# A change to a kernel

A Trainium2 kernel in raw Bass. Each change is traced through the code before it is run; then its result is given, and at the end why.

## The inputs

The reference program's inputs, by name, type and shape:

~~~text
x: float32 [3125, 64]
src: int32 [53125]
dst: int32 [53125]
edge_attr_16: float32 [53125, 16]
L0_gnn_W1: float32 [64, 64]
L0_gnn_b1: float32 [64]
L0_gnn_W2: float32 [64, 64]
L0_gnn_b2: float32 [64]
L0_gnn_gamma: float32 [64]
L0_gnn_beta: float32 [64]
L1_gnn_W1: float32 [64, 256]
L1_gnn_b1: float32 [256]
L1_gnn_W2: float32 [256, 256]
L1_gnn_b2: float32 [256]
L1_gnn_W3: float32 [256, 64]
L1_gnn_b3: float32 [64]
L2_gnn_enc_W: float32 [64, 64]
L2_gnn_enc_b: float32 [64]
L2_gnn_msg_W1: float32 [3, 144, 64]
L2_gnn_msg_b1: float32 [3, 64]
L2_gnn_msg_W2: float32 [3, 64, 64]
L2_gnn_msg_b2: float32 [3, 64]
L2_gnn_gru_Wih: float32 [3, 64, 192]
L2_gnn_gru_Whh: float32 [3, 64, 192]
L2_gnn_gru_bih: float32 [3, 192]
L2_gnn_gru_bhh: float32 [3, 192]
L2_gnn_ro_W1: float32 [64, 64]
L2_gnn_ro_b1: float32 [64]
L2_gnn_ro_W2: float32 [64, 64]
L2_gnn_ro_b2: float32 [64]
L3_gnn_W1: float32 [64, 64]
L3_gnn_a_src1: float32 [64]
L3_gnn_a_dst1: float32 [64]
L3_gnn_b1: float32 [64]
L3_gnn_W2: float32 [64, 64]
L3_gnn_a_src2: float32 [64]
L3_gnn_a_dst2: float32 [64]
L3_gnn_b2: float32 [64]
~~~

## The kernel

This version passes the check below. Parts that the changes do not touch are left out, as marked.

~~~python
from contextlib import ExitStack
import concourse.bass as bass
from concourse import mybir
F32 = mybir.dt.float32
I32 = mybir.dt.int32
I16 = mybir.dt.int16
BF16 = mybir.dt.bfloat16
ALU = mybir.AluOpType
ACT = mybir.ActivationFunctionType
AX = mybir.AxisListType
P = 128
N, E, D = 3125, 53125, 64
NT = -(-N // P)
NP = NT * P
COLS, GROUPS = 8, 4
SPAN = COLS * GROUPS
L = -(-E // P)
L = -(-L // SPAN) * SPAN
EP = P * L
NG = L // COLS
TRIPS = L // SPAN
RING, QRING, ERING = 8, 4, 4
W = D + 1
WG = D + 2
HID = 256
EF = 16
CH = 512
NC = -(-NP // CH)
# ... lines 29 to 31 left out
NLAYER = 3
# ... lines 33 to 53 left out
    return not any(u in name for u in UNFILLED)
# ... lines 55 to 61 left out
for _name, _c in ORDER:
    if is_filled(_name):
        _count["P"] += 1
        FILLED_AT[_name, _c] = _count["P"]
# ... lines 66 to 74 stand in the diff
        out, n = [], 0
        for h in sorted(set(self.hot), reverse=True):
            js = [j for j in range(GROUPS) if self.hot[j] == h]
            out.append((h, js, n))
            n += h * len(js)
# ... lines 80 to 87 stand in the diff
BANKS_BEFORE = [sum(w.banks for w in PASSES[:k]) * TRIPS for k in range(len(PASSES) + 1)]
GATHERED = []
_seen = [0] * RING
for _k in range(len(PASSES)):
    for _g in range(NG):
# ... lines 93 to 100 stand in the diff
    return (k * NG + g) // RING
# ... lines 102 to 105 left out
class Chain:
    def __init__(self, eng, sem):
        self.eng, self.sem, self.n = eng, sem, 0
    def link(self, ins):
        ins.then_inc(self.sem, 1)
        self.n += 1
        self.eng.wait_ge(self.sem, self.n)
# ... lines 113 to 116 left out
def build(nc, a, out):
    with ExitStack() as ctx:
        ctx.enter_context(nc.allow_non_contiguous_dma(reason="a few columns of one value per partition"))
        def sb(name, shape, dt=F32):
            return ctx.enter_context(nc.sbuf_tensor(name, shape, dt))
        def sem(name):
            return ctx.enter_context(nc.semaphore(name))
        def dram(name, shape, dt=F32):
            return nc.dram_tensor(name, shape, dt, kind="Internal").ap()
        tab = [dram(f"tab{k}", (NP, WG if k >= 5 else D)) for k in range(7)]
        qtab = [dram(f"qtab{l}", (NP, D)) for l in range(NLAYER)]
        adtab = [dram(f"adtab{l}", (NP, 2)) for l in range(2)]
        q_at_start = dram("q_at_start", (EP, D))
        ad_at_start = dram("ad_at_start", (EP, 2))
# ... lines 131 to 136 stand in the diff
        FM = [big[:, PLACE[k] * NP:(PLACE[k] + 1) * NP] for k in range(8)]
        spans = sb("spans", [P, NP])
        src_i = sb("src_i", [P, L], I32)
        dst_f = sb("dst_f", [P, L + 1])
        same = sb("same", [P, L])
        pen = sb("pen", [P, L])
        running_max = sb("running_max", [P, L + 1])
        ad_e = sb("ad_e", [P, L, 2])
        xN = sb("xN", [P, NT, D])
        yN = sb("yN", [P, NT, W])
# ... lines 147 to 153 stand in the diff
        zero_row = sb("zero_row", [P, WG])
        opener = sb("opener", [P, 256 + 3 * WG], BF16)
        q_row = sb("q_row", [P, NLAYER, D])
        ad_row = sb("ad_row", [P, 2, 2])
        ident = sb("ident", [P, P])
        ones = sb("ones", [P, 1])
        node_i = sb("node_i", [P, NT], I32)
        node_f = sb("node_f", [P, NT])
        edge_row = sb("edge_row", [P, NT])
        count = sb("count", [P, NT])
        first = sb("first", [P, NT])
# ... lines 165 to 175 left out
        tail = sb("tail", [P, 2])
# ... lines 177 to 186 left out
        pair = sb("pair", [P, 2, 2, COLS])
# ... lines 188 to 203 left out
        c1 = sb("c1", [P, 4])
# ... lines 205 to 211 stand in the diff
        w_n = sb("w_n", [P, NLAYER, P])
        b_z, b_r = sb("b_z", [P, NLAYER, 2]), sb("b_r", [P, NLAYER, 2])
        b_n = sb("b_n", [P, NLAYER, 2])
        ro1, ro2, c_ro = sb("ro1", [P, D]), sb("ro2", [D, D]), sb("c_ro", [D, 2])
        gw = sb("gw", [D, 2, D])
# ... lines 217 to 230 stand in the diff
        dst_tail = ad_e[:].rearrange("p l o -> p (l o)")[:, 0:14].bitcast(I32)
        ps = ctx.enter_context(nc.psum_tensor("ps", [P, 8, 512], F32))
        src_in, edges_in, x_in, weights_in = sem("src_in"), sem("edges_in"), sem("x_in"), sem("weights_in")
        hot_src_in, hot_src_made, hot_src_out = sem("hot_src_in"), sem("hot_src_made"), sem("hot_src_out")
        consts_made = sem("consts_made")
        zero_made, zeros_out = sem("zero_made"), sem("zeros_out")
        rows_ready, rows_in, rows_used = sem("rows_ready"), sem("rows_in"), sem("rows_used")
        first_ready, first_out, first_in = sem("first_ready"), sem("first_out"), sem("first_in")
        prep_done = sem("prep_done")
        pens_ready, pens_turned = sem("pens_ready"), sem("pens_turned")
        lasts_ready, lasts_turned = sem("lasts_ready"), sem("lasts_turned")
        filled, done_a, done_v = sem("filled"), sem("done_a"), sem("done_v")
        vchain = sem("vchain")
# ... lines 244 to 249 stand in the diff
        q_in = [sem(f"q_in{s}") for s in range(QRING)]
        ef_in = [sem(f"ef_in{s}") for s in range(ERING)]
        edge_product, edge_added = sem("edge_product"), sem("edge_added")
        edge_summed, clipped = sem("edge_summed"), sem("clipped")
        summed = sem("summed")
        gap_ready, weighted = sem("gap_ready"), sem("weighted")
        sums_in = [sem(f"sums_in{c}") for c in range(NC)]
        table_out, qtable_out = sem("table_out"), sem("qtable_out")
        q_scattered, q_row_in = sem("q_scattered"), sem("q_row_in")
# ... lines 259 to 265 left out
        OPEN = 8
        def done(name, c):
            return (done_a if WHO[name] == "A" else done_v), DONE_AT[name, c]
        src_d, dst_d, x_d, ef_d = a["src"], a["dst"], a["x"], a["edge_attr_16"]
        FILL = lambda name, c: (filled, FILLED_AT[name, c])
        STATE = FM[1][D:P]
        pq = FM[6].rearrange("p (t d) -> p t d", t=NT)
        def chunk_of(table, c):
            return table.rearrange("(t p) d -> p t d", p=P)[:, tiles(c).start:tiles(c).stop]
        def chunk(x, c, width=D):
            return x[:, tiles(c).start:tiles(c).stop, 0:width]
        def rows_of(k, g):
            return ringG[:, slot_of(k, g), 0:COLS * PASSES[k].width]
# ... lines 279 to 286 stand in the diff
        ad_g = ad_at_start.rearrange("(p l) d -> p (l d)", p=P)
        wih, whh = (a[f"L2_gnn_gru_W{n}"].rearrange("l k n -> k l n") for n in ("ih", "hh"))
        bih, bhh = (a[f"L2_gnn_gru_b{n}"].rearrange("l (g d) -> d l g", g=3) for n in ("ih", "hh"))
        weight_loads = [
# ... lines 291 to 297 left out
            (c13[:], a["L1_gnn_b3"].unsqueeze(1)),
# ... lines 299 to 306 stand in the diff
            (w_rz[D:P, :, 0:D], whh[:, :, D:2 * D]), (w_rz[D:P, :, D:P], whh[:, :, 0:D]),
            (w_n[0:D, :, 0:D], wih[:, :, 2 * D:]), (w_n[D:P, :, D:P], whh[:, :, 2 * D:]),
            (b_r[D:P, :, 0], bih[:, :, 0]), (b_r[D:P, :, 1], bhh[:, :, 0]),
            (b_z[0:D, :, 0], bih[:, :, 1]), (b_z[0:D, :, 1], bhh[:, :, 1]),
            (b_n[D:P, :, 0], bih[:, :, 2]), (b_n[D:P, :, 1], bhh[:, :, 2]),
            (ro1[D:P], a["L2_gnn_ro_W1"]), (ro2[:], a["L2_gnn_ro_W2"]),
# ... lines 313 to 324 stand in the diff
            sp.dma_start(src_i[:], src_d).then_inc(src_in, 16)
            for n in range(len(HOT_SETS)):
                sp.dma_start(hot_stage[n][:], a[f"hot_src{n}"]).then_inc(hot_src_in, 16)
            sp.dma_start(dst_i, dst_d[:, 0:L - 14]).then_inc(edges_in, 16)
            sp.dma_start(dst_tail, dst_d[:, L - 14:L]).then_inc(edges_in, 16)
            sp.dma_start(beside_i[1:P, 0:1], dst_d[0:P - 1, L - 1:L]).then_inc(edges_in, 16)
# ... lines 331 to 334 left out
            def load_sources(k, i):
# ... lines 336 to 349 stand in the diff
                    sp.wait_ge(edge_summed, l * NG + g - QRING + 2)
                sp.dma_start(ringQ[:, g % QRING, :], q_g[:, g * COLS * D:(g + 1) * COLS * D]
                             ).then_inc(q_in[g % QRING], 16)
            def store_sums(k, g):
                w = PASSES[k].width
                sp.wait_ge(summed, k * NG + g + 1)
                sp.dma_start((sums_g if w == D else sums_wg)[:, g * COLS * w:(g + 1) * COLS * w], rows_of(k, g)
                             ).then_inc(slot_open[slot_of(k, g)], 16)
            def trip(k, i, l=None):
                if i == 0:
                    load_sources(k, 2)
                if i + 3 < TRIPS:
                    load_sources(k, i + 3)
                for j in range(GROUPS):
                    g = i * GROUPS + j
                    if l is not None:
                        if g + ERING < NG:
                            load_edges(l, g + ERING)
                        if g + QRING - 1 < NG and g:
                            load_starts(l, g + QRING - 1)
                    store_sums(k, g)
# ... lines 371 to 381 stand in the diff
            sp.wait_ge(first_out, 32)
            sp.dma_start(nxt[:], first_d[1:NP + 1].rearrange("(t p) o -> p (t o)", p=P)).then_inc(first_in, 16)
# ... lines 384 to 397 stand in the diff
                    load_edges(l, g)
                for c in range(NC):
                    sp.wait_ge(*done(f"pq{l}", c))
                    sp.dma_start(chunk_of(tab[2 + l], c), chunk(pq, c)).then_inc(table_out, 16)
                    sp.dma_start(chunk_of(qtab[l], c), chunk(pq, c, 2 * D)[:, :, D:]).then_inc(qtable_out, 16)
                sp.wait_ge(q_scattered, 16 * NT * (l + 1))
# ... lines 404 to 427 left out
        def _(pool):
# ... lines 429 to 483 left out
            for l in range(2):
# ... lines 485 to 490 left out
                pool.wait_ge(adtab_out, 16 * NC * (l + 1))
# ... lines 492 to 495 left out
        def _(act):
            def evict(k, i):
# ... lines 498 to 508 stand in the diff
                act.wait_ge(edge_summed, l * NG + g + 1)
                nc.scalar.activation(rows_of(2 + l, g), rows_of(2 + l, g), ACT.Relu).then_inc(clipped, 1)
            def weigh(l, g):
                act.wait_ge(gap_ready, l * NG + g + 1)
                nc.scalar.activation(expo[:, g % 2], pair[:, g % 2], ACT.Exp).then_inc(weighted, 1)
                act.wait_ge(weighted, (l * NG + g) * (COLS + 2) + 1)
                rows = rows_of(5 + l, g).rearrange("p (u d) -> p u d", d=WG)
                at = g * COLS + 1
                nc.scalar.copy(rows[:, :, 0], running_max[:, at:at + COLS]).then_inc(weighted, 1)
                for u in range(COLS):
# ... lines 519 to 524 stand in the diff
                        g = i * GROUPS + j
                        if k == 0:
                            zero_starts(g)
                        elif 2 <= k < 5:
# ... lines 529 to 536 stand in the diff
# ... lines 537 to 541 left out
            def bank(c, lo=0, hi=D):
# ... lines 543 to 612 left out
        def _(v):
# ... lines 614 to 635 left out
            def start_piece(k, i, q):
                way, m = PASSES[k], k * TRIPS + i
                if q == 0:
                    v.wait_ge(src_hot_in[m % 2], 16 * (m // 2 + 1))
                if i == 0:
                    if q == 0 and k:
                        v.wait_ge(bank_done, BANKS_BEFORE[k])
                elif q < len(TILES) - 1:
                    v.wait_ge(hot_used, (len(TILES) - 1) * (m - 1) + q + 1)
# ... lines 645 to 655 stand in the diff
                    start_piece(k, i, q)
                    for x in range(len(TILES[q])):
                        make_tile(k, i, q, x)
            def take_products(k, i):
                way, m, first_g = PASSES[k], k * TRIPS + i, i * GROUPS
                part, w, s0 = parts_of(way), way.width, slot_of(k, first_g)
                v.wait_ge(evicted, OPEN + BANKS_BEFORE[k] + (i + 1) * way.banks)
                link(v.tensor_tensor(part[:, :, 1], part[:, :, 1], part[:, :, 2], ALU.add))
                if stores_before(k, first_g):
# ... lines 665 to 671 stand in the diff
                v.sem_inc(parts_used, 1)
# ... lines 673 to 680 left out
            def pooled_trip(k, i):
                take_products(k, i)
                ahead = i + 2 if i + 2 < TRIPS else None
                for j in range(GROUPS):
                    g = i * GROUPS + j
                    s = slot_of(k, g)
                    rows = rows_of(k, g)
                    v.wait_ge(gathered[s], 16 * GATHERED[k * NG + g])
                    for u in range(COLS):
                        if u == 0:
                            if g:
                                v.wait_ge(summed, k * NG + g)
                        else:
                            v.wait_ge(vchain, row_done)
                        ins = running(k, g, u, rows, before_of(k, g))
                        if u < COLS - 1:
                            row_done = chain.mark(ins)
                        else:
                            ins.then_inc(summed, 1)
                        if ahead is not None:
                            if u == 1:
                                start_piece(k, ahead, j)
                            if u:
                                make_tile(k, ahead, j, u - 1)
            def message_trip(l, i):
# ... lines 706 to 708 left out
                for j in range(GROUPS):
                    g = i * GROUPS + j
                    s = slot_of(k, g)
                    rows, q = rows_of(k, g), ringQ[:, g % QRING, :]
# ... lines 713 to 724 stand in the diff
                        if x < COLS and after is not None:
# ... lines 726 to 818 left out
            def message_table(l):
                def go(c):
                    v.wait_ge(*FILL(f"pq{l}", c))
                    return v.tensor_tensor(chunk(pq, c, P), banked(c, P), b_pq[:, l, :].unsqueeze(1).to_broadcast(
# ... lines 823 to 828 stand in the diff
# ... lines 829 to 831 left out
            link(v.memset(running_max[:, 0:1], -BIG))
# ... lines 833 to 838 stand in the diff
            v.wait_ge(edges_in, 6 * 16)
            link(v.tensor_copy(dst_f[:, 0:L - 14], dst_i))
# ... lines 841 to 843 left out
            link(v.tensor_copy(tail[:], tail_i[:]))
# ... lines 845 to 881 stand in the diff
            link(v.tensor_scalar(no_edge[:], has[:], BIG, -BIG, ALU.mult, ALU.add))
            link(v.tensor_scalar(tmp[:], nxt[:], -1.0 - EP, None, ALU.add))
            link(v.tensor_tensor(tmp[:], tmp[:], has[:], ALU.mult))
            link(v.tensor_scalar(tmp[:], tmp[:], float(EP), None, ALU.add))
            link(v.tensor_copy(end_i[:], tmp[:]))
# ... lines 887 to 899 stand in the diff
# ... lines 900 to 922 left out
            v.tensor_tensor(bn[:, 7:8], c0[:, 3:4], bn[:, 6:7], ALU.subtract).then_inc(bn_scale_ready, 1)
            run_wave("gin0_end", {"l0_back": back("l0_back"), "l0_norm": norm("l0", xN)})
            split_table(1, xN[:])
            make_unit(1, 0)
# ... lines 927 to 932 stand in the diff
# ... lines 933 to 1041 left out
        def _(pe):
# ... lines 1043 to 1070 left out
            def product(pairs, rows=D):
                def go(c):
                    n = cols(c)
                    for q, (wt, x) in enumerate(pairs):
                        mm = pe.matmul(ps[0:rows, c, 0:n.stop - n.start], wt, x[:, n], start=(q == 0),
# ... lines 1076 to 1078 left out
            def node_product(x, wt, width):
                def go(c):
                    for j, t in enumerate(tiles(c)):
                        mm = pe.matmul(ps[:, c, j * P:j * P + width], x[:, t * P:(t + 1) * P], wt, start=True,
# ... lines 1083 to 1155 stand in the diff
                "l1_w1a": product([(w11[:, 0:P], FM[0][0:D])], P), "l1_w1b": product([(w11[:, P:HID], FM[0][0:D])], P),
# ... lines 1157 to 1159 left out
                "l2_T": turn(xN), "enc": product([(enc_w[:], FM[0][0:D])], P),
# ... lines 1161 to 1166 stand in the diff
                        f"agg{l}": product([(w_m2[:, l, :], FM[0][0:W])]),
# ... lines 1168 to 1171 left out
                if l < NLAYER - 1:
                    work[f"pq{l + 1}"] = node_product(STATE, w_pq[D:P, l + 1, :], 2 * D)
                run_wave(f"gru{l}", work)
# ... lines 1175 to 1183 stand in the diff
                pe.transpose(ps[:, 7, 0:1], car_row[:, 1, :], ones[0:1, :]).then_inc(carries_turned, 1)
# ... lines 1185 to 1200 left out
    for n, hot in enumerate(HOT_SETS):
# ... lines 1202 to 1211 left out
~~~

## The check

Each version is built for the chip and then run in the instruction-level simulator with its race detector on. The run must end, and the outputs must be finite and agree with the reference within bounds. A version can fail by a data race, a semaphore race, a deadlock, NaN or inf, wrong values, a read of memory that it has not written, or a refusal by the build. The simulator fills memory that was never written with NaN and refuses most reads of bytes that still belong to an earlier tile. The race detector takes semaphore waits and drains, with what follows from them, as order. Queue order serves between TensorE's matmuls and transposes, except in the row-tile case below; on another engine it does not order a compute instruction's write after an earlier compute instruction's read, whatever the distance. It also counts as data races, when nothing orders them, two engines on one PSUM bank and 32-partition quadrant, reads included; two matmuls from different row tiles of one tiling mode into one bank and quadrant; and two Pool instructions in which different Q7 cores both read or both write the same 16 partitions, the cores being counted from each operand's start partition. A wait on an engine's compute instruction covers its earlier compute instructions. Most reads of SBUF or PSUM bytes last written under another tensor's name are refused, padding included.

## Change 1, to the kernel above

~~~diff
--- before.py
+++ after.py
@@ -66,9 +66,13 @@
     _count[WHO[_name]] += 1
     DONE_AT[_name, _c] = _count[WHO[_name]]
 class Pass:
-    def __init__(self, k, hot, width=D):
-        self.k, self.hot, self.width, self.u = k, hot, width, sum(hot)
+    def __init__(self, k, hot, width=D, lent=(0, 0, 0, 0)):
+        self.k, self.hot, self.width, self.u, self.lent = k, hot, width, sum(hot), lent
         self.banks = -(-self.u // 2)
+    def mine(self, q):
+        return TILES[q][:len(TILES[q]) - self.lent[q]]
+    def theirs(self, q):
+        return TILES[q][len(TILES[q]) - self.lent[q]:]
     def cold(self, j):
         return COLS - self.hot[j]
     def places(self):
@@ -80,8 +84,10 @@
         return out
     def columns(self):
         return [j * COLS + COLS - h + x for h, js, _ in self.places() for j in js for x in range(h)]
-GIN_HOT, MSG_HOT, GAT_HOT = (3, 2, 3, 2), (2, 2, 2, 2), (3, 2, 3, 2)
-PASSES = ([Pass(k, GIN_HOT) for k in range(2)] + [Pass(2 + l, MSG_HOT) for l in range(NLAYER)]
+TILES = [range(0, 7), range(7, 13), range(13, 19), range(19, NT)]
+FIRST_HOT, GIN_HOT, MSG_HOT, GAT_HOT = (3, 2, 3, 2), (3, 3, 3, 2), (3, 2, 3, 2), (3, 3, 3, 2)
+LENT = (2, 2, 1, 1)
+PASSES = ([Pass(0, FIRST_HOT), Pass(1, GIN_HOT)] + [Pass(2 + l, MSG_HOT, lent=LENT) for l in range(NLAYER)]
           + [Pass(5 + l, GAT_HOT, WG) for l in range(2)])
 HOT_SETS = sorted({way.hot for way in PASSES}, reverse=True)
 UMAX = max(way.u for way in PASSES)
@@ -93,8 +99,13 @@
         _s = (_k * NG + _g) % RING
         _seen[_s] += PASSES[_k].cold(_g % GROUPS)
         GATHERED.append(_seen[_s])
-TILES = [range(0, 7), range(7, 13), range(13, 19), range(19, NT)]
-AHEAD = 2
+AHEAD = 3
+EDGE_OPEN, EBANK = 1, 5
+COMBOS = [(0, 0), (0, 1), (0, 2), (1, 0), (1, 1), (1, 2), (2, 0), (2, 1)]
+EIGHTH = L * EF // 8
+FAR = 3
+COUNTED = [range(n * 5, n * 5 + 5) for n in range(5)]
+FIRST_AT = 9
 def slot_of(k, g):
     return (k * NG + g) % RING
 def stores_before(k, g):
@@ -131,6 +142,7 @@
         sums = dram("sums", (EP + 1, D))
         sums_w = dram("sums_w", (EP + 1, WG))
         first_d = dram("first_d", (NP + 1, 1))
+        ef_mix = dram("ef_mix", (len(COMBOS) * EF, L * P), BF16)
         hot_src = [dram(f"hot_src{n}", (TRIPS, sum(hot) * P), I16) for n, hot in enumerate(HOT_SETS)]
         big = sb("big", [P, 8 * NP])
         PLACE = {0: 0, 2: 1, 3: 2, 4: 3, 5: 4, 7: 5, 6: 6, 1: 7}
@@ -147,7 +159,7 @@
         gN = sb("gN", [P, NT, WG])
         ringG = sb("ringG", [P, RING, COLS * WG])
         ringQ = sb("ringQ", [P, QRING, COLS * D])
-        ringE = sb("ringE", [64, ERING // 2, COLS * P])
+        ringE = sb("ringE", [P, ERING, COLS * P], BF16)
         src_hot_b = sb("src_hot_b", [P, UMAX * P], I16)
         hot_stage = [sb(f"hot_stage{n}", [P, TRIPS * sum(hot)], I32) for n, hot in enumerate(HOT_SETS)]
         hot_stage_h = [sb(f"hot_stage_h{n}", [P, TRIPS * sum(hot)], I16) for n, hot in enumerate(HOT_SETS)]
@@ -205,7 +217,10 @@
         c13 = sb("c13", [D, 1])
         enc_w, enc_b = sb("enc_w", [D, P]), sb("enc_b", [P, 1])
         w_pq = sb("w_pq", [P, NLAYER, 2 * D])
-        w_e = sb("w_e", [64, NLAYER, D])
+        w_e = sb("w_e", [P, NLAYER * D])
+        w_e_parts = sb("w_e_parts", [P, 3, NLAYER * D], BF16)
+        w_e_mix = sb("w_e_mix", [P, NLAYER * D], BF16)
+        node_minus = sb("node_minus", [P, NT])
         b_pq = sb("b_pq", [P, NLAYER, 2 * D])
         w_m2 = sb("w_m2", [W, NLAYER, D])
         w_rz = sb("w_rz", [P, NLAYER, P])
@@ -217,14 +232,26 @@
         g_src, g_dst, g_b = sb("g_src", [P, 2, D]), sb("g_dst", [P, 2, D]), sb("g_b", [P, 2, D])
         def split_of(way):
             return FM[7].bitcast(BF16)[:, 0:NT * 3 * way.width].rearrange("p (t j) -> p t j", t=NT)
+        beyond = big[:, 6 * NP:8 * NP]
         def hot_of(way):
-            return big[:, 0:5 * NP].bitcast(BF16)[:, 0:NT * way.u * P].rearrange("p (t e) -> p t e", t=NT)
-        def beside_hot(way):
-            return FM[5] if 2 <= way.k < 5 else ringQ[:].rearrange("p s n -> p (s n)")
+            size = way.u * P
+            fit = min(NT, 5 * NP * 2 // size)
+            near = big[:, 0:5 * NP].bitcast(BF16)[:, 0:fit * size].rearrange("p (t e) -> p t e", t=fit)
+            far = beyond.bitcast(BF16)[:, 0:FAR * size].rearrange("p (t e) -> p t e", t=FAR)
+            return [near[:, t] if t < fit else far[:, t - fit] for t in range(NT)]
         def parts_of(way):
-            return beside_hot(way)[:, 0:way.u * 3 * way.width].rearrange("p (u k d) -> p u k d", k=3, d=way.width)
+            if way.k == 0:
+                home = ringQ[:].rearrange("p s n -> p (s n)")
+            elif 2 <= way.k < 5:
+                home = FM[6]
+            else:
+                home = beyond[:, FAR * UMAX * P // 2:]
+            return home[:, 0:way.u * 3 * way.width].rearrange("p (u k d) -> p u k d", k=3, d=way.width)
         def rest_of(way):
-            return beside_hot(way)[:, 0:NT * way.width].rearrange("p (t d) -> p t d", d=way.width)
+            home = yN[:].rearrange("p t d -> p (t d)") if 2 <= way.k < 5 else ringQ[:].rearrange("p s n -> p (s n)")
+            return home[:, 0:NT * way.width].rearrange("p (t d) -> p t d", d=way.width)
+        ef_raw = [ringQ[:].rearrange("p s n -> p (s n)")[:, n * EIGHTH:(n + 1) * EIGHTH] for n in range(2)]
+        ef_parts = ringE[:].rearrange("p s n -> p (s n)")[:, 0:3 * EIGHTH].rearrange("p (k n) -> p k n", k=3)
         src_hot = [FM[7][:, 2496:2496 + UMAX * P // 2].bitcast(I16), src_hot_b[:]]
         zeros = gN[:].rearrange("p t d -> p (t d)")[:, 0:2 * L]
         dst_i = gN[:].rearrange("p t d -> p (t d)")[:, 2 * L:3 * L - 14].bitcast(I32)
@@ -244,6 +271,9 @@
         split_ready = sem("split_ready")
         src_hot_in = [sem(f"src_hot_in{s}") for s in range(2)]
         hot_ready, hot_used = sem("hot_ready"), sem("hot_used")
+        gap_made, lent_ready = sem("gap_made"), sem("lent_ready")
+        ef_raw_in, ef_split, ef_mix_out = [sem(f"ef_raw_in{n}") for n in range(2)], sem("ef_split"), sem("ef_mix_out")
+        w_e_split, w_e_in = sem("w_e_split"), sem("w_e_in")
         bank_done, evicted, parts_used = sem("bank_done"), sem("evicted"), sem("parts_used")
         gathered = [sem(f"gathered{s}") for s in range(RING)]
         slot_open = [sem(f"slot_open{s}") for s in range(RING)]
@@ -279,8 +309,9 @@
         def last_row_of(k):
             w = PASSES[k].width
             return rows_of(k, NG - 1)[:, (COLS - 1) * w:]
-        def e_rows(s):
-            return slice(32 * (s % 2), 32 * (s % 2) + EF), s // 2
+        ef_raw_d = ef_d.rearrange("f (h x) -> (f h) x", h=8)
+        def ef_mix_d(k):
+            return ef_mix[k * EF:(k + 1) * EF].rearrange("f (h x) -> (f h) x", h=8)
         sums_g = sums[0:EP].rearrange("(p l) d -> p (l d)", p=P)
         sums_wg = sums_w[0:EP].rearrange("(p l) d -> p (l d)", p=P)
         q_g = q_at_start.rearrange("(p l) d -> p (l d)", p=P)
@@ -299,8 +330,6 @@
             (enc_w[:, D:P], a["L2_gnn_enc_W"]), (enc_b[D:P], a["L2_gnn_enc_b"].unsqueeze(1)),
             (w_pq[D:P, :, 0:D], a["L2_gnn_msg_W1"][:, 0:D, :].rearrange("l k n -> k l n")),
             (w_pq[D:P, :, D:2 * D], a["L2_gnn_msg_W1"][:, D:2 * D, :].rearrange("l k n -> k l n")),
-            (w_e[0:EF], a["L2_gnn_msg_W1"][:, 2 * D:, :].rearrange("l k n -> k l n")),
-            (w_e[32:32 + EF], a["L2_gnn_msg_W1"][:, 2 * D:, :].rearrange("l k n -> k l n")),
             (w_m2[0:D], a["L2_gnn_msg_W2"].rearrange("l k n -> k l n")),
             (w_m2[D:W], a["L2_gnn_msg_b2"].unsqueeze(0)),
             (w_rz[0:D, :, 0:D], wih[:, :, D:2 * D]), (w_rz[0:D, :, D:P], wih[:, :, 0:D]),
@@ -313,12 +342,18 @@
             (c_ro[:, 0:1], a["L2_gnn_ro_b1"].unsqueeze(1)), (c_ro[:, 1:2], a["L2_gnn_ro_b2"].unsqueeze(1)),
             (b_pq[:, :, D:2 * D], a["L2_gnn_msg_b1"].partition_broadcast(P)),
         ]
+        for n in range(len(COMBOS)):
+            weight_loads.append((w_e[n * EF:(n + 1) * EF].rearrange("k (l n) -> k l n", l=NLAYER),
+                                 a["L2_gnn_msg_W1"][:, 2 * D:, :].rearrange("l k n -> k l n")))
         for l in range(2):
             weight_loads += [
                 (gw[:, l, :], a[f"L3_gnn_W{l + 1}"]),
                 (g_src[:, l, :], a[f"L3_gnn_a_src{l + 1}"].partition_broadcast(P)),
                 (g_dst[:, l, :], a[f"L3_gnn_a_dst{l + 1}"].partition_broadcast(P)),
                 (g_b[:, l, :], a[f"L3_gnn_b{l + 1}"].partition_broadcast(P))]
+        def lent_by(m):
+            return len(TILES) * sum(any(PASSES[n // TRIPS].lent) for n in range(m + 1)) if any(
+                PASSES[m // TRIPS].lent) else 0
         block = ctx.enter_context(nc.Block())
         @block.sync
         def _(sp):
@@ -336,14 +371,15 @@
                 m, way = k * TRIPS + i, PASSES[k]
                 if m >= 2:
                     sp.wait_ge(hot_ready, len(TILES) * (m - 1))
+                    if lent_by(m - 2):
+                        sp.wait_ge(lent_ready, lent_by(m - 2))
                 sp.dma_start(src_hot[m % 2][:, 0:way.u * P],
                              hot_src[HOT_SETS.index(way.hot)][i:i + 1].rearrange("o e -> (o e)").partition_broadcast(P)
                              ).then_inc(src_hot_in[m % 2], 16)
             def load_edges(l, g):
                 if g >= ERING:
                     sp.wait_ge(edge_product, l * NG + g - ERING + 1)
-                lanes, half = e_rows(g % ERING)
-                sp.dma_start(ringE[lanes, half, :], ef_d[:, g * COLS * P:(g + 1) * COLS * P]
+                sp.dma_start(ringE[:, g % ERING, :], ef_mix[:, g * COLS * P:(g + 1) * COLS * P]
                              ).then_inc(ef_in[g % ERING], 16)
             def load_starts(l, g):
                 if g >= QRING:
@@ -371,11 +407,20 @@
             def next_sources(k):
                 load_sources(k, 0)
                 load_sources(k, 1)
+            def load_features(n):
+                if n >= 2:
+                    sp.wait_ge(ef_split, n - 1)
+                sp.dma_start(ef_raw[n % 2], ef_raw_d[:, n * EIGHTH:(n + 1) * EIGHTH]).then_inc(ef_raw_in[n % 2], 16)
+            def store_features(n):
+                sp.wait_ge(ef_split, n + 1)
+                for k, (x, _) in enumerate(COMBOS):
+                    sp.dma_start(ef_mix_d(k)[:, n * EIGHTH:(n + 1) * EIGHTH], ef_parts[:, x]).then_inc(ef_mix_out, 16)
             sp.wait_ge(hot_src_out, 16 * len(HOT_SETS))
             next_sources(0)
             for dst, s in weight_loads:
                 sp.dma_start(dst, s).then_inc(weights_in, 16)
-            trip(0, 0)
+            for i in range(FIRST_AT + 1):
+                trip(0, i)
             sp.wait_ge(first_ready, 1)
             sp.dma_start(first_d[0:NP].rearrange("(t p) o -> p (t o)", p=P), first[:]).then_inc(first_out, 16)
             sp.dma_start(first_d[NP:NP + 1], tail[P - 1:P, 1:2]).then_inc(first_out, 16)
@@ -384,14 +429,25 @@
             row = first_d.rearrange("n o -> (n o)")
             sp.dma_start(FM[1], row[0:NP].partition_broadcast(P)).then_inc(first_in, 16)
             sp.dma_start(FM[6], row[1:NP + 1].partition_broadcast(P)).then_inc(first_in, 16)
-            for i in range(1, TRIPS):
+            for i in range(FIRST_AT + 1, TRIPS):
                 trip(0, i)
+            sp.wait_ge(w_e_split, 1)
+            for k, (_, y) in enumerate(COMBOS):
+                sp.dma_start(w_e_mix[k * EF:(k + 1) * EF], w_e_parts[k * EF:(k + 1) * EF, y]).then_inc(w_e_in, 16)
             next_sources(1)
             for c in range(NC):
                 sp.wait_ge(*done("l0_norm", c))
                 sp.dma_start(chunk_of(tab[1], c), chunk(xN, c)).then_inc(table_out, 16)
+            sp.wait_ge(split_ready, 2)
+            load_features(0)
+            load_features(1)
             for i in range(TRIPS):
                 trip(1, i)
+                if i < 8:
+                    store_features(i)
+                    if i + 2 < 8:
+                        load_features(i + 2)
+            sp.wait_ge(ef_mix_out, 16 * 8 * len(COMBOS))
             for l in range(NLAYER):
                 next_sources(2 + l)
                 for g in range(ERING):
@@ -498,11 +554,37 @@
                 way, m = PASSES[k], k * TRIPS + i
                 if m:
                     act.wait_ge(parts_used, m)
+                if i == 0 and 2 <= k < 5:
+                    act.wait_ge(q_scattered, 16 * NT * (k - 1))
+                    act.wait_ge(qtable_out, 16 * NC * (k - 1))
+                    act.wait_ge(table_out, 16 * NC * k)
                 for b in range(way.banks):
+                    n = min(2, way.u - 2 * b)
                     act.wait_ge(bank_done, BANKS_BEFORE[k] + i * way.banks + b + 1)
-                    nc.scalar.copy(parts_of(way)[:, 2 * b:2 * b + 2].rearrange("p u k d -> p u (k d)"),
-                                   ps[:, b, :].rearrange("p (u x) -> p u x", u=2)[:, :, 0:3 * way.width]
+                    nc.scalar.copy(parts_of(way)[:, 2 * b:2 * b + n].rearrange("p u k d -> p u (k d)"),
+                                   ps[:, b, :].rearrange("p (u x) -> p u x", u=2)[:, 0:n, 0:3 * way.width]
                                    ).then_inc(evicted, 1)
+            gaps_made = [0]
+            def make_lent(k, i, q):
+                way, m = PASSES[k], k * TRIPS + i
+                if q == 0:
+                    act.wait_ge(src_hot_in[m % 2], 16 * (m // 2 + 1))
+                if i == 0:
+                    if q == 0:
+                        act.wait_ge(bank_done, BANKS_BEFORE[k])
+                        act.wait_ge(*done(f"pq{k - 2}", NC - 1))
+                elif q < len(TILES) - 1:
+                    act.wait_ge(hot_used, (len(TILES) - 1) * (m - 1) + q + 1)
+                else:
+                    act.wait_ge(bank_done, BANKS_BEFORE[k] + i * way.banks)
+                for t in way.theirs(q):
+                    nc.scalar.activation(hot_of(way)[t], src_hot[m % 2][:, 0:way.u * P], ACT.Abs,
+                                         bias=node_minus[:, t:t + 1]).then_inc(gap_made, 1)
+                for t in way.theirs(q):
+                    gaps_made[0] += 1
+                    act.wait_ge(gap_made, gaps_made[0])
+                    ins = nc.scalar.activation(hot_of(way)[t], hot_of(way)[t], ACT.Relu, bias=ones[:, 0:1], scale=-1.0)
+                ins.then_inc(lent_ready, 1)
             def zero_starts(g):
                 act.dma_start(q_g[:, g * ZERO_W:(g + 1) * ZERO_W], zeros[:, 0:ZERO_W]).then_inc(zeros_out, 16)
             def clip(l, g):
@@ -519,6 +601,11 @@
                     nc.scalar.activation(rows[:, u, 1:WG], rows[:, u, 1:WG], ACT.Copy, scale=expo[:, g % 2, 1, u:u + 1]
                                          ).then_inc(weighted, 1)
             def act_pass(k):
+                lent = any(PASSES[k].lent)
+                if lent:
+                    for i in range(2):
+                        for q in range(len(TILES)):
+                            make_lent(k, i, q)
                 evict(k, 0)
                 for i in range(TRIPS):
                     for j in range(GROUPS):
@@ -529,8 +616,10 @@
                             clip(k - 2, g)
                         elif k >= 5:
                             weigh(k - 5, g)
-                        if j == 1 and i + 1 < TRIPS:
+                        if j == (GROUPS - 1 if lent else 1) and i + 1 < TRIPS:
                             evict(k, i + 1)
+                        if lent and i + 2 < TRIPS:
+                            make_lent(k, i + 2, j)
             def drain(out_ap, in_ap, fn, bias=0.0):
                 return nc.scalar.activation(out_ap, in_ap, fn, bias=bias)
             def run_wave(phase, work):
@@ -645,11 +734,12 @@
                 else:
                     v.wait_ge(bank_done, BANKS_BEFORE[k] + i * way.banks)
             def make_tile(k, i, q, x):
-                if x < len(TILES[q]):
-                    way, m, t = PASSES[k], k * TRIPS + i, TILES[q][x]
-                    ins = v.tensor_scalar(hot_of(way)[:, t], src_hot[m % 2][:, 0:way.u * P], node_f[:, t:t + 1], None,
+                way, m = PASSES[k], k * TRIPS + i
+                if x < len(way.mine(q)):
+                    t = way.mine(q)[x]
+                    ins = v.tensor_scalar(hot_of(way)[t], src_hot[m % 2][:, 0:way.u * P], node_f[:, t:t + 1], None,
                                           ALU.is_equal)
-                    if x == len(TILES[q]) - 1:
+                    if x == len(way.mine(q)) - 1:
                         ins.then_inc(hot_ready, 1)
             def make_unit(k, i):
                 for q in range(len(TILES)):
@@ -665,7 +755,7 @@
                     for s in range(s0, s0 + GROUPS):
                         v.wait_ge(slot_open[s], 16 * stores_before(k, first_g))
                 for h, js, n in way.places():
-                    step = js[1] - js[0]
+                    step = js[1] - js[0] if len(js) > 1 else 1
                     to = ringG[:, s0 + js[0]:s0 + js[-1] + 1:step, (COLS - h) * w:COLS * w]
                     both, lead = (part[:, n:n + h * len(js), x].rearrange("p (j h) d -> p j h d", h=h) for x in (1, 0))
                     link(v.tensor_tensor(to.rearrange("p j (h d) -> p j h d", d=w), both, lead, ALU.add))
@@ -713,12 +803,12 @@
                     after = ringQ[:, (g + 1) % QRING, :] if g + 1 < NG else None
                     v.wait_ge(gathered[s], 16 * GATHERED[k * NG + g])
                     v.wait_ge(edge_product, l * NG + g + 1)
-                    v.tensor_tensor(rows, rows, ps[:, 6 + g % 2, :], ALU.add).then_inc(edge_added, 1)
+                    v.tensor_tensor(rows, rows, ps[:, EBANK + g % 3, :], ALU.add).then_inc(edge_added, 1)
                     if after is not None:
                         v.wait_ge(q_in[(g + 1) % QRING], 16 * (l * (NG // QRING) + (g + 1) // QRING + 1))
                     if ahead is not None:
                         start_piece(k, ahead, j)
-                    v.wait_ge(edge_added, l * NG + g + 1)
+                    v.wait_ge(edge_added, EDGE_OPEN + l * NG + g + 1)
                     v.tensor_tensor(rows, rows, q, ALU.add).then_inc(edge_summed, 1)
                     row_done = q_done = None
                     for x in range(COLS + AHEAD):
@@ -823,6 +913,7 @@
                         [P, len(tiles(c)), P]), ALU.add)
                 return go
             v.memset(zeros, 0.0).then_inc(zero_made, 1)
+            v.sem_inc(edge_added, EDGE_OPEN)
             link(v.memset(zero_row[:], 0.0))
             link(v.memset(opener[:], 0.0))
             link(v.memset(b_pq[:, :, 0:D], 0.0))
@@ -833,6 +924,7 @@
             link(v.memset(pen_row[:], -BIG))
             v.wait_ge(consts_made, 7)
             link(v.tensor_copy(node_f[:], node_i[:]))
+            link(v.tensor_scalar(node_minus[:], node_f[:], -1.0, None, ALU.mult))
             v.wait_ge(x_in, 16)
             split_table(0, xN[:])
             make_unit(0, 0)
@@ -845,37 +937,52 @@
             link(v.tensor_copy(beside[:], beside_i[:]))
             link(v.tensor_tensor(same[:, 0:1], dst_f[:, 0:1], beside[:, 0:1], ALU.is_equal))
             link(v.tensor_tensor(same[:, 1:L], dst_f[:, 1:L], dst_f[:, 0:L - 1], ALU.is_equal))
+            make_unit(0, 1)
+            pooled_trip(0, 0)
             link(v.tensor_scalar(pen[:], same[:], BIG, -BIG, ALU.mult, ALU.add))
             link(v.tensor_copy(FM[6], FM[1].bitcast(I32)))
+            pooled_trip(0, 1)
             link(v.tensor_copy(below[:, 0:1], dst_f[:, 0:1]))
             link(v.memset(below[0:1, 0:1], -1.0))
             link(v.tensor_scalar(tmp[:, 0:1], beside[:, 1:2], 0.0, BIG, ALU.is_lt, ALU.mult))
             link(v.tensor_tensor(below[:, 1:2], beside[:, 1:2], tmp[:, 0:1], ALU.add))
             link(v.tensor_scalar(spans[:], FM[6], below[:, 0:1], None, ALU.is_gt))
+            pooled_trip(0, 2)
             link(v.tensor_scalar(FM[1], FM[6], below[:, 1:2], None, ALU.is_gt))
             v.tensor_tensor(spans[:], spans[:], FM[1], ALU.subtract).then_inc(rows_ready, 1)
+            pooled_trip(0, 3)
             link(v.tensor_tensor(flag[:, 0:1], beside[:, 0:1], dst_f[:, 0:1], ALU.is_equal))
             link(v.tensor_tensor(flag[:, 1:2], beside[:, 1:2], dst_f[:, L - 1:L], ALU.is_equal))
             link(v.tensor_tensor(flag[:, 2:3], dst_f[:, 0:1], dst_f[:, L - 1:L], ALU.is_equal))
             link(v.tensor_tensor(flag[:, 3:4], flag[:, 0:1], flag[:, 1:2], ALU.mult))
             link(v.tensor_tensor(flag[:, 3:4], flag[:, 3:4], flag[:, 2:3], ALU.mult))
             v.tensor_scalar(flag[:, 4:5], flag[:, 3:4], BIG, -BIG, ALU.mult, ALU.add).then_inc(pens_ready, 1)
-            make_unit(0, 1)
-            pooled_trip(0, 0)
-            for t in range(NT):
-                v.wait_ge(rows_in, t + 1)
-                bank = 5 + t % 3
-                link(v.tensor_scalar(running_max[:, 1:L + 1], ps[:, bank, 0:L], node_f[:, t:t + 1], 0.0, ALU.is_lt, ALU.add,
-                                     accum_out=count[:, t:t + 1]))
-                v.tensor_copy(edge_row[:, t:t + 1], ps[:, bank, L:L + 1]).then_inc(rows_used, 1)
-            v.wait_ge(rows_used, NT)
-            v.scalar_tensor_tensor(first[:], edge_row[:], float(L), count[:], ALU.mult, ALU.add).then_inc(first_ready, 1)
+            pooled_trip(0, 4)
+            for n, batch in enumerate(COUNTED):
+                for t in batch:
+                    v.wait_ge(rows_in, t + 1)
+                    bank = 5 + t % 3
+                    link(v.tensor_scalar(running_max[:, 1:L + 1], ps[:, bank, 0:L], node_f[:, t:t + 1], 0.0, ALU.is_lt,
+                                         ALU.add, accum_out=count[:, t:t + 1]))
+                    v.tensor_copy(edge_row[:, t:t + 1], ps[:, bank, L:L + 1]).then_inc(rows_used, 1)
+                if n == len(COUNTED) - 1:
+                    v.wait_ge(rows_used, NT)
+                    v.scalar_tensor_tensor(first[:], edge_row[:], float(L), count[:], ALU.mult, ALU.add
+                                           ).then_inc(first_ready, 1)
+                pooled_trip(0, 5 + n)
             v.wait_ge(pens_turned, 1)
             link(v.tensor_copy(pen_row[:, 0:P], ps[0:1, 7, 0:P]))
             v.tensor_scalar(last_row[:], pen_row[:, 1:P + 1], -1.0, None, ALU.is_lt).then_inc(lasts_ready, 1)
             v.wait_ge(lasts_turned, 1)
             link(v.tensor_copy(last_of[:], ps[:, 7, 0:1]))
-            pooled_trip(0, 1)
+            v.wait_ge(weights_in, 16 * len(weight_loads))
+            link(v.tensor_tensor(b_z[0:D, :, 0], b_z[0:D, :, 0], b_z[0:D, :, 1], ALU.add))
+            link(v.tensor_tensor(b_r[D:P, :, 0], b_r[D:P, :, 0], b_r[D:P, :, 1], ALU.add))
+            link(v.tensor_copy(w_e_parts[:, 0], w_e[:]))
+            link(v.tensor_tensor(w_e[:], w_e[:], w_e_parts[:, 0], ALU.subtract))
+            link(v.tensor_copy(w_e_parts[:, 1], w_e[:]))
+            v.tensor_tensor(w_e_parts[:, 2], w_e[:], w_e_parts[:, 1], ALU.subtract).then_inc(w_e_split, 1)
+            pooled_trip(0, 10)
             v.wait_ge(first_in, 48)
             link(v.tensor_tensor(has[:], nxt[:], first[:], ALU.is_gt))
             link(v.tensor_tensor(deg[:], nxt[:], first[:], ALU.subtract))
@@ -887,13 +994,10 @@
             link(v.tensor_scalar(tmp[:], has[:], float(-SKIP), float(SKIP), ALU.mult, ALU.add))
             link(v.tensor_tensor(tmp[:], tmp[:], first[:], ALU.add))
             link(v.tensor_copy(start_i[:], tmp[:]))
+            pooled_trip(0, 11)
             link(v.tensor_scalar(FM[1], FM[1], tail[:, 0:1], None, ALU.is_le))
-            link(v.scalar_tensor_tensor(spans[:], FM[6], tail[:, 1:2], FM[1], ALU.is_gt, ALU.mult))
-            v.wait_ge(weights_in, 16 * len(weight_loads))
-            link(v.tensor_tensor(b_z[0:D, :, 0], b_z[0:D, :, 0], b_z[0:D, :, 1], ALU.add))
-            v.tensor_tensor(b_r[D:P, :, 0], b_r[D:P, :, 0], b_r[D:P, :, 1], ALU.add).then_inc(prep_done, 1)
-            for i in range(2, TRIPS):
-                pooled_trip(0, i)
+            v.scalar_tensor_tensor(spans[:], FM[6], tail[:, 1:2], FM[1], ALU.is_gt, ALU.mult).then_inc(prep_done, 1)
+            pooled_trip(0, 12)
             def chunk_stats(c):
                 v.wait_ge(*done("l0_w2", c))
                 n = slice(c * CH, min(N, (c + 1) * CH))
@@ -927,6 +1031,15 @@
             make_unit(1, 1)
             for i in range(TRIPS):
                 pooled_trip(1, i)
+                if i < 8:
+                    raw = ef_raw[i % 2]
+                    v.wait_ge(ef_raw_in[i % 2], 16 * (i // 2 + 1))
+                    if i:
+                        v.wait_ge(ef_mix_out, 16 * len(COMBOS) * i)
+                    link(v.tensor_copy(ef_parts[:, 0], raw))
+                    link(v.tensor_tensor(raw, raw, ef_parts[:, 0], ALU.subtract))
+                    link(v.tensor_copy(ef_parts[:, 1], raw))
+                    v.tensor_tensor(ef_parts[:, 2], raw, ef_parts[:, 1], ALU.subtract).then_inc(ef_split, 1)
             v.wait_ge(table_out, 16 * NC)
             run_wave("gin1", {"l1_carry": node_sums("l1_carry", 1, add_x), "l1_back": back("l1_back"),
                               "l1_norm": norm("l1", xN), "pq0": message_table(0)})
@@ -1083,73 +1196,88 @@
                                        stop=True)
                     return mm
                 return go
-            def fetch_piece(k, i, q, first):
+            def fetch_piece(k, at, q, first):
                 way = PASSES[k]
-                hot, split = hot_of(way), split_of(way)
-                pe.wait_ge(hot_ready, i * len(TILES) + (k * TRIPS * len(TILES) + q + 1))
+                hot, split, n = hot_of(way), split_of(way), 3 * PASSES[k].width
+                pe.wait_ge(hot_ready, at(len(TILES), k * TRIPS * len(TILES) + q + 1))
+                if way.lent[q]:
+                    pe.wait_ge(lent_ready, at(len(TILES), (k - 2) * TRIPS * len(TILES) + q + 1))
                 for t in TILES[q]:
                     for u in range(way.u):
-                        b, at = u // 2, u % 2 * 256
-                        if t == 0 and at == 0 and not first:
-                            pe.wait_ge(evicted, i * way.banks + (OPEN + BANKS_BEFORE[k] - way.banks + b + 1))
-                        opens, n = t == 0 and at == 0, 3 * way.width
-                        mm = pe.matmul(ps[:, b, 0:256 + n] if opens else ps[:, b, at:at + n],
-                                       hot[:, t, u * P:(u + 1) * P], opener[:, 0:256 + n] if opens else split[:, t],
-                                       start=opens, stop=(t == NT - 1 and at > 0))
-                        if t == NT - 1 and at:
+                        b, to = u // 2, u % 2 * 256
+                        pair, closes = 2 * b + 1 < way.u, u % 2 or u == way.u - 1
+                        if t == 0 and to == 0 and not first:
+                            pe.wait_ge(evicted, at(way.banks, OPEN + BANKS_BEFORE[k] - way.banks + b + 1))
+                        opens = t == 0 and to == 0
+                        wide = opens and pair
+                        mm = pe.matmul(ps[:, b, 0:256 + n] if wide else ps[:, b, to:to + n],
+                                       hot[t][:, u * P:(u + 1) * P], opener[:, 0:256 + n] if wide else split[:, t],
+                                       start=opens, stop=bool(t == NT - 1 and closes))
+                        if t == NT - 1 and closes:
                             mm.then_inc(bank_done, 1)
                 if q < len(TILES) - 1:
                     mm.then_inc(hot_used, 1)
-            def fetch_unit(k, i, first=False):
+            def fixed(i):
+                return lambda times, plus: i * times + plus
+            def looped(i, step=1, plus_i=0):
+                return lambda times, plus: i * (times * step) + (times * plus_i + plus)
+            def fetch_unit(k, at, first=False):
                 for q in range(len(TILES)):
-                    fetch_piece(k, i, q, first)
-            def edge_products(l, g, s, waits):
-                lanes, half = e_rows(s)
-                pe.wait_ge(ef_in[s], waits[0])
-                if waits[1] is not None:
-                    pe.wait_ge(edge_added, waits[1])
+                    fetch_piece(k, at, q, first)
+            def edge_products(l, s, bank, loaded, added):
+                pe.wait_ge(ef_in[s], loaded)
+                if added is not None:
+                    pe.wait_ge(edge_added, added)
                 for u in range(COLS):
-                    mm = pe.matmul(ps[:, 6 + s % 2, u * D:(u + 1) * D], ringE[lanes, half, u * P:(u + 1) * P],
-                                   w_e[lanes, l, :], start=True, stop=True)
+                    mm = pe.matmul(ps[:, EBANK + bank, u * D:(u + 1) * D], ringE[:, s, u * P:(u + 1) * P],
+                                   w_e_mix[:, l * D:(l + 1) * D], start=True, stop=True)
                 mm.then_inc(edge_product, 1)
             def message_pass(l):
                 k, loads = 2 + l, l * (NG // ERING)
+                def single(g):
+                    edge_products(l, g % ERING, g % 3, 16 * (loads + g // ERING + 1),
+                                  EDGE_OPEN + l * NG + g - 2 if l * NG + g > 2 else None)
                 for g in range(2):
-                    edge_products(l, g, g, (16 * (loads + 1), None))
-                fetch_unit(k, 0, True)
-                with pe.Fori(1, TRIPS) as i:
-                    for q in range(len(TILES)):
-                        fetch_piece(k, i, q, False)
-                        s = (q + 2) % ERING
-                        edge_products(l, None, s, (i * 16 + 16 * (loads + (q + 2) // ERING),
-                                                   i * GROUPS + (l * NG + q + 1 - GROUPS)))
+                    single(g)
+                fetch_unit(k, fixed(0), True)
+                with pe.Fori(0, (TRIPS - 1) // 3) as r:
+                    for x in range(3):
+                        at = looped(r, 3, x + 1)
+                        for q in range(len(TILES)):
+                            fetch_piece(k, at, q, False)
+                            g = 4 * x + q + 2
+                            edge_products(l, g % ERING, g % 3, r * 48 + 16 * (loads + g // ERING + 1),
+                                          r * 12 + (EDGE_OPEN + l * NG + g - 2))
                 for g in range(NG - 2, NG):
-                    edge_products(l, g, g % ERING, (16 * (loads + g // ERING + 1), l * NG + g - 1))
+                    single(g)
             pe.wait_ge(split_ready, 1)
-            fetch_unit(0, 0, True)
-            fetch_unit(0, 1)
+            fetch_unit(0, fixed(0), True)
+            with pe.Fori(1, 6) as i:
+                fetch_unit(0, looped(i))
             pe.wait_ge(rows_ready, 1)
-            for t in range(NT):
-                if t >= 3:
-                    pe.wait_ge(rows_used, t - 2)
-                pe.matmul(ps[:, 5 + t % 3, 0:L + 1], spans[:, t * P:(t + 1) * P], dst_f[:], start=True, stop=True
-                          ).then_inc(rows_in, 1)
+            for n, batch in enumerate(COUNTED):
+                for t in batch:
+                    if t >= 3:
+                        pe.wait_ge(rows_used, t - 2)
+                    pe.matmul(ps[:, 5 + t % 3, 0:L + 1], spans[:, t * P:(t + 1) * P], dst_f[:], start=True, stop=True
+                              ).then_inc(rows_in, 1)
+                fetch_unit(0, fixed(6 + n))
             pe.wait_ge(rows_used, NT)
             pe.wait_ge(pens_ready, 1)
             pe.transpose(ps[0:1, 7, 0:P], flag[:, 4:5], ident[:]).then_inc(pens_turned, 1)
             pe.wait_ge(lasts_ready, 1)
             pe.transpose(ps[:, 7, 0:1], last_row[:], ones[0:1, :]).then_inc(lasts_turned, 1)
-            with pe.Fori(2, TRIPS) as i:
-                fetch_unit(0, i)
+            with pe.Fori(11, TRIPS) as i:
+                fetch_unit(0, looped(i))
             pe.wait_ge(weights_in, 16 * len(weight_loads))
             pe.wait_ge(summed, NG)
             run_wave("gin0", {"l0_carry": carries(last_row_of(0)), "l0_T": turn(yN),
                               "l0_w1": product([(w01[:], FM[0][0:D])]), "l0_w2": product([(w02[:], FM[1][0:D])])})
             run_wave("gin0_end", {"l0_back": turn_back(FM[1])})
             pe.wait_ge(split_ready, 2)
-            fetch_unit(1, 0, True)
+            fetch_unit(1, fixed(0), True)
             with pe.Fori(1, TRIPS) as i:
-                fetch_unit(1, i)
+                fetch_unit(1, looped(i))
             pe.wait_ge(summed, 2 * NG)
             run_wave("gin1", {
                 "l1_carry": carries(last_row_of(1)), "l1_T": turn(yN),
@@ -1161,6 +1289,8 @@
                 "pq0": node_product(STATE, w_pq[D:P, 0, :], 2 * D)})
             for l in range(NLAYER):
                 pe.wait_ge(split_ready, 3 + l)
+                if l == 0:
+                    pe.wait_ge(w_e_in, 16 * len(COMBOS))
                 message_pass(l)
                 pe.wait_ge(summed, (3 + l) * NG)
                 work = {f"carry{l}": carries(last_row_of(2 + l)), f"T{l}": turn(yN, W),
@@ -1175,9 +1305,9 @@
             for l in range(2):
                 k = 5 + l
                 pe.wait_ge(split_ready, k + 1)
-                fetch_unit(k, 0, True)
+                fetch_unit(k, fixed(0), True)
                 with pe.Fori(1, TRIPS) as i:
-                    fetch_unit(k, i)
+                    fetch_unit(k, looped(i))
                 pe.wait_ge(maxima_ready, l + 1)
                 pe.transpose(ps[0:1, 7, 0:P], running_max[:, L:L + 1], ident[:]).then_inc(maxima_turned, 1)
                 pe.wait_ge(carries_ready, l + 1)
~~~

### Trace

1. Hunks in order.
- `Pass` gains `lent`, `mine`, `theirs`.
- Hot sets become (3,2,3,2) for passes 0 and 2-4, and (3,3,3,2) for passes 1, 5, 6. `AHEAD` is 3. `EBANK`, `COMBOS`, `FAR`, `COUNTED` are new.
- DRAM `ef_mix` is new. `ringE` becomes bf16 on 128 partitions. `w_e`, `w_e_parts`, `w_e_mix`, `node_minus` are new or resized.
- `hot_of`, `parts_of`, `rest_of` move; `ef_raw` and `ef_parts` alias ringQ and ringE.
- Semaphores `gap_made`, `lent_ready`, `ef_raw_in`, `ef_split`, `ef_mix_out`, `w_e_*` are new.
- SP: lent waits, feature loads and stores, `first_d` moved after trip 9.
- ACT: `evict` waits, `make_lent`.
- VectorE: prep spread over pass 0, feature split, edge bank `g % 3`.
- PE: odd-unit banks, lent waits, row counting in batches, message loop by three.

2. Sizes. N=3125 gives NT=25, NP=3200; L=416, NG=52, TRIPS=13. u=10 gives 1280 bf16 per tile, fit=25, exactly 5·NP fp32 words. u=11 gives 1408, fit=22, and tiles 22-24 go to `beyond`, 2112 words. Parts then start at 2112 and need 11·3·66=2178, ending at 4290 of 6400. `src_hot[0]` runs 2496+704=3200, exactly the end of FM[7]; the split needs 2475 words. `ef_raw` needs 2·832 of 2048 and `ef_parts` 2496 of 4096 bf16. SBUF grows by 1152+384+100+256+234=2126 bytes; `ringE` keeps 8192. The growth is small.

3. Are the odd banks sound? With u=11 there are 6 banks, and bank 5 holds only u=10. `pair` is false, so a 3·width matmul with `start=True` opens it, and `closes` is true through `u == way.u - 1`. `evict` uses `n = min(2, way.u - 2 * b)` = 1, so no unwritten half is read. In `take_products` js=[3] takes step 1. This closes.

4. Can pass 0 deadlock around row counting? PE does units 0-5, then batch n and unit 6+n. VectorE runs trips 0-4, which make units 2-6, then batch n and trip 5+n. Batch 0 needs only `rows_ready`, raised before trip 3. Trip 5 makes unit 7 and waits for unit 6's `hot_used`, which PE issues after batch 0. Trip 9 makes unit 11 and waits for unit 10, after batch 4. VectorE then waits `pens_turned`; PE has only unit 10 before that transpose. Trip 10 needs unit 11 used, and PE reaches it after `lasts_ready`, raised first. Pass 0 has 5 banks, so row counting in banks 5-7 is apart.

5. SP runs trips 0-9, then waits `first_ready`, raised before trip 9 on VectorE. Trip 9 has already loaded unit 12. VectorE needs `first_in` after trip 10, whose stores SP performs later; trip 10's slots come from trip 8's stores. No cycle appears. `weights_in` precedes trip 0 on SP. Where Pool waits on `prep_done` is left out.

6. Does FM[1]/FM[6] reuse during prep race? Pass 0 keeps its tiles in places 0-4 and parts in ringQ (1920 words). The DMAs into FM[1] and FM[6] follow `first_ready`, after the VectorE reads. The final `spans` operation is not linked, but later linked instructions cover it before pass 1 writes tile 22 into FM[6].

7. Feature split. SP loads eighths 0 and 1 after `split_ready` 2, so ringQ's rest is dead. After trip i VectorE waits `ef_raw_in[i % 2]` at 16·(i//2+1) and `ef_mix_out` at 128·i. Store i follows `ef_split` i+1; load i+2 waits the same value. For i=0 nothing is overwritten; for i=7 the wait is 896, exactly seven stores of eight. SP then waits 1024 before any `ringE` load. Eight combinations of 16 rows fill 128 partitions, and `w_e_mix` has matching rows; the omitted term is the smallest, (2,2).

8. Edge products. Loop groups are 12r+4x+q+2: 2 to 49, with 0, 1, 50, 51 separate. 12r is divisible by 4 and 3, so slot and bank are static. Load value is 48r+16(13l+g//4+1), correct. At g=2, l=0 the wait is 1, met by `sem_inc(edge_added, EDGE_OPEN)`; g=3 waits 2, group 0's add. For l=1, g=0 uses bank 5, of the edge groups last used by group 51, while its wait is only 51. Is that a bank race? PE first waits `summed` for all of layer 0 and `split_ready`, which orders the old read. Closed.

9. Lent tiles. `Abs(src - node)` is 0 on equality and at least 1 otherwise; bf16 rounding keeps that, and `Relu(1 - x)` yields 1 or 0. By the Trainium skill's ScalarE page the bias may be a [128,1] operand. Each Relu waits its own `gap_made`. Mine lengths are 5,4,5,5, so `hot_ready` stays 4 per unit; `lent_ready` also gives 4. PE waits both.

10. Can ACT deadlock? Units 0 and 1 are made before `evict(k, 0)`; unit 1 needs unit 0's matmuls, and the first unit has no evicted wait. In iteration i, piece j waits unit i+1 piece j, whose opening needs `evict(k, i)`, already issued. PE between pieces needs group 4i+j-2 added, available at clip 4i+j. At j=3 `evict(k, i+1)` is issued before the last lent piece. `load_sources` for i+3 waits unit i+1's pieces, made in iteration i-1. At m-2=26 `lent_by` is 4. No cycle.

11. Message parts now occupy FM[6], the pq buffer. `evict` waits `q_scattered`, `qtable_out` and `table_out` at NC·k; for k=2 that is 14 stores, tab[1] and tab[2]. `bank_done` puts it after the split. The first lent write over FM[0]-FM[5] waits `done(pq, NC-1)`, the wave's tail.

12. Message `rest_of` now overwrites yN words 0-1599, including the 65th column of most tiles. `turn(yN, W)` reads that column later. Is it rewritten in each layer, after the split? The lines that write it are left out, and printed prep stores `deg` only in its own tile. A once-only write would give wrong sums; the printed lines do not decide it.

13. Passes 5 and 6 write FM[1] and FM[6]. The wave before pass 5 precedes on PE, and `evict` waits PE's `bank_done`. The readout's lines are left out.

14. Every printed count, bank and wait agrees. The riskiest new access is ACT's write of lent tiles over PE's operands, ordered by `hot_used` and, for the last piece, `bank_done`. The remaining doubt is yN's extra column, which would show as wrong values. The forecast is a pass.

Verdict before the run: it passes the check (chance of passing: 66 in 100).

### Result

The version passed the check. It also gave the right result on a Trainium2 chip.

## Why change 1 passed

A near version deadlocked:

~~~text
DeadlockException: Deadlock detected!
simulate(): machine quiescent with 30 timeline(s) still parked — deadlock:
  core 0 I-14237: parked on SemWait { wait: SyncWait { sync_type: semaphore, id: 129, ant_name: Some("hot_used"), wait_mode: sem_ge_imm, wait_value: Some(16), wait_reg: None }, receive_overhead_ns: 7 }
  core 0 I-163: parked on SemWait { wait: SyncWait { sync_type: semaphore, id: 169, ant_name: Some("summed"), wait_mode: sem_ge_imm, wait_value: Some(17), wait_reg: None }, receive_overhead_ns: 0 }
[cut]
~~~

From that version to this one:

~~~diff
--- before.py
+++ after.py
@@ -1253,5 +1253,5 @@
             pe.wait_ge(split_ready, 1)
             fetch_unit(0, fixed(0), True)
-            with pe.Fori(1, 5) as i:
+            with pe.Fori(1, 6) as i:
                 fetch_unit(0, looped(i))
             pe.wait_ge(rows_ready, 1)
@@ -1262,5 +1262,5 @@
                     pe.matmul(ps[:, 5 + t % 3, 0:L + 1], spans[:, t * P:(t + 1) * P], dst_f[:], start=True, stop=True
                               ).then_inc(rows_in, 1)
-                fetch_unit(0, fixed(5 + n))
+                fetch_unit(0, fixed(6 + n))
             pe.wait_ge(rows_used, NT)
             pe.wait_ge(pens_ready, 1)
@@ -1268,5 +1268,5 @@
             pe.wait_ge(lasts_ready, 1)
             pe.transpose(ps[:, 7, 0:1], last_row[:], ones[0:1, :]).then_inc(lasts_turned, 1)
-            with pe.Fori(10, TRIPS) as i:
+            with pe.Fori(11, TRIPS) as i:
                 fetch_unit(0, looped(i))
             pe.wait_ge(weights_in, 16 * len(weight_loads))
~~~

The tightest place is the interleaving of pass 0 with the row counting. VectorE runs `pooled_trip(0, 4)` before its first batch in `COUNTED`. That trip makes unit 6, and `start_piece` waits `hot_used` at 3·(6−1)+q+1, so 16, 17 and 18 for the first three pieces. The last piece waits `bank_done` at 30. Together they need all of unit 5.

PE's batch 0 cannot finish until VectorE counts. At t=3 it meets `pe.wait_ge(rows_used, t - 2)`, which needs 1, and VectorE raises `rows_used` only after trip 4. Unit 5 must therefore come before that wait, and `with pe.Fori(1, 6) as i:` puts it before batch 0.

The near version looped over units 1 to 4 and issued unit 5 after batch 0. `hot_used` stopped at 5·3=15, and the message shows a wait for 16. The parked wait for `summed` 17 is likely SP's `store_sums` for group 16, the first group of trip 4. The rule comes from the code: two in-order queues each wait on something that the other issues later.

The rest also fits. Trip 5 waits on unit 6, after batch 0; trip 9 on unit 10, after batch 4; trip 10 on unit 11, after `lasts_ready`.

The trace in hindsight. The forecast was right, but step 4, on which the order rests, is incomplete and has a false sentence. It says "Batch 0 needs only `rows_ready`". At t=3 and t=4 the batch also waits `rows_used` at 1 and 2, which VectorE gives only after trip 4. The step tests trips 5, 9 and 10 but skips trip 4, whose wait for `hot_used` 16 to 18 is the binding one. The other recounted numbers hold. Step 11 is wrong to say FM[0]-FM[5]: by `PLACE`, the message tiles in places 0-4 cover FM[0] and FM[2] to FM[5], while FM[1], which holds `STATE`, lies at place 7 and is not written.

Step 12 rested on left-out lines; the pass settles that the 65th column of `yN` does no visible harm. The left-out users of `prep_done` in step 5 and the left-out readout in step 13 are settled likewise.

To carry over. When work of two engines is newly interleaved, check for each engine's last step before the shared batch which unit it waits for, and that the other engine issues that unit before any wait inside the batch that needs the first engine.
